# A change to a kernel

A Trainium2 kernel in raw Bass for eight cores. Each change is traced through the code before it is run; then its result is given, and at the end why.

## The inputs

From the reference program:

~~~python
kernel_name = 'mk_recurrent_d1_jaxref_1024_8783a4'
~~~

The reference program's inputs, by name, type and shape, before any split over the cores:

~~~text
L0_attn_x: float32 [8, 4096, 1024]
L0_attn_decay_logit: float32 [1024]
L0_attn_W: float32 [1024, 1024]
L0_attn_b: float32 [1024]
L0_attn_conv_w: float32 [1024, 1, 5]
L0_attn_conv_b: float32 [1024]
L0_ffn_cn_w1: float32 [1024, 1024]
L0_ffn_cn_b1: float32 [1024]
L0_ffn_cn_w2: float32 [1024, 512]
L0_ffn_cn_b2: float32 [512]
L0_ffn_cn_w3: float32 [512, 256]
L0_ffn_cn_b3: float32 [256]
L0_ffn_cn_w4: float32 [256, 1]
L0_ffn_cn_b4: float32 [1]
L0_ffn_gc_w1: float32 [1024, 512]
L0_ffn_gc_b1: float32 [512]
L0_ffn_gc_w2: float32 [512, 256]
L0_ffn_gc_b2: float32 [256]
L0_ffn_gc_w3: float32 [256, 1]
L0_ffn_gc_b3: float32 [1]
L0_ffn_adaptive_range: float32 [1]
~~~

## The kernel

This version passes the check below. Parts that the changes do not touch are left out, as marked.

~~~python
import numpy as np
from contextlib import ExitStack
import concourse.bass as bass
import concourse.mybir as mybir
from concourse.bass_utils import run_bass_kernel_spmd
F32 = mybir.dt.float32
BF16 = mybir.dt.bfloat16
AF = mybir.ActivationFunctionType
ALU = mybir.AluOpType
AX = mybir.AxisListType
P = 128
D = 1024
NCH = D // P
T = 4096
TT = 256
NT = T // TT
NB = T // P
EPS = 1e-5
N_CORES = 8
GROUPS = [(0,), (1,), (2, 3), (4, 5), (6, 7), (8, 9), (10, 11), (12, 13), (14,), (15,)]
def group_of(i):
    return [i in g for g in GROUPS].index(True)
SV_DL = 0
SV_BATT = 8
SV_CONVB = 16
# ... lines 26 to 30 left out
SV_CW = 44
SV_W4 = 84
SV_G3 = 86
SV = 88
def build_nc():
    nc = bass.Bass("TRN2", target_bir_lowering=False)
    xt = nc.dram_tensor("x_t", [NT, P, NCH * TT], F32, kind="ExternalInput").ap()
    xr_h = nc.dram_tensor("x_n", [NT, P, 2 * D], F32, kind="ExternalInput").ap()
    wts_h = nc.dram_tensor("w_ret_t", [4, P, 2 * D], F32, kind="ExternalInput").ap()
    w1_h = nc.dram_tensor("cn_w1", [P, NCH, D], F32, kind="ExternalInput").ap()
    w2_h = nc.dram_tensor("cn_w2", [P, NCH, 512], F32, kind="ExternalInput").ap()
    w3_h = nc.dram_tensor("cn_w3", [P, 4, 256], F32, kind="ExternalInput").ap()
    g1_h = nc.dram_tensor("gc_w1", [P, NCH, 512], F32, kind="ExternalInput").ap()
    g2_h = nc.dram_tensor("gc_w2", [P, 4, 256], F32, kind="ExternalInput").ap()
    sv_h = nc.dram_tensor("svec", [P, SV], F32, kind="ExternalInput").ap()
    sr_h = nc.dram_tensor("srow", [1, 4], F32, kind="ExternalInput").ap()
    yt = nc.dram_tensor("y_t", [NT, P, NCH * TT], F32, kind="ExternalOutput").ap()
    scr = nc.dram_tensor("scr_stats", [NB * 2 * P], F32, kind="Internal").ap()
    uses = [0] * 8
    slot = {}
    held = [None] * 8
    def place(key, bank):
        slot[key] = (bank, uses[bank], held[bank])
        uses[bank] += 1
        held[bank] = key
    held[6] = ("z", 0)
    held[7] = ("z", 1)
    place(("mr", 0), 4)
    place(("mr", 1), 5)
    for j in range(4):
        place(("u", 0, j), (2 * j) % 6)
        place(("v", 0, j), (2 * j + 1) % 6)
    place(("l2", 0, 0, 0), 2)
    place(("l2", 0, 0, 1), 3)
    place(("l3", 0, 0), 4)
    place(("l4", 0, 0), 5)
    for d in range(4):
        place(("a", 0, d), d)
    place("gz", 4)
    place("g1", 5)
    place("g2", 6)
    place("g3", 7)
    for k in range(NT):
        if k > 0:
            place(("a", k, 0), 0)
            place(("a", k, 1), 1)
            place(("a", k, 2), 5)
            place(("a", k, 3), 6)
        place(("l2", k, 1, 0), 2)
        place(("l2", k, 1, 1), 3)
        place(("l3", k, 1), 4)
        place(("l4", k, 1), 7)
        if k + 1 < NT:
            for j in range(4):
                place(("u", k + 1, j), 2 * j)
                place(("v", k + 1, j), 2 * j + 1)
        place(("l2", k, 2, 0), 0)
        place(("l2", k, 2, 1), 1)
        if k + 1 < NT:
            place(("l2", k + 1, 0, 0), 2)
            place(("l2", k + 1, 0, 1), 3)
        place(("l3", k, 2), 4)
        if k + 1 < NT:
            place(("l3", k + 1, 0), 5)
        place(("l4", k, 2), 6)
        if k + 1 < NT:
            place(("l4", k + 1, 0), 7)
    with ExitStack() as ctx:
        e_ = ctx.enter_context
        def sb(name, shape, dt):
            return e_(nc.sbuf_tensor(name, shape, dt))
        def sem(name):
            return e_(nc.semaphore(name))
        wtsb = sb("wtsb", [P, NCH, D], BF16)
# ... lines 105 to 123 left out
        ones_f = sb("ones_f", [P, P], F32)
# ... lines 125 to 129 left out
        stat = sb("stat", [P, NB, 2], F32)
# ... lines 131 to 133 left out
        MR = sb("MR", [P, 512], F32)
# ... lines 135 to 139 left out
        Vs = sb("Vs", [P, NCH, TT], F32)
        h1 = [sb(f"h1_{i}", [P, NCH, TT], BF16) for i in range(2)]
        h2 = [sb(f"h2_{i}", [P, 4, TT], BF16) for i in range(2)]
        h3 = [sb(f"h3_{i}", [P, 2, TT], BF16) for i in range(2)]
# ... lines 144 to 149 left out
        be3 = sb("be3", [P, TT], F32)
        sv_ = [sb(f"sret{i}", [P, NCH * TT], F32) for i in range(2)]
        Zb = sb("Zb", [P, NCH * TT], F32)
        Gb = sb("Gb", [P, NCH * TT], F32)
        xr = [sb(f"xr{i}", [P, NCH * TT], F32) for i in range(2)]
        pb = [e_(nc.psum_tensor(f"pb{i}", [P, 512], F32)) for i in range(8)]
        gw1b = pre[:].rearrange("p a b t -> p (a b t)").bitcast(BF16).rearrange("p (c m) -> p c m", c=NCH)
        ring = [xr[0], xr[1], Zb, Gb, xn[2]]
        z_row = scanb[0:1].rearrange("p c t -> p (c t)")
        spread = scanb[:].rearrange("p c t -> p (c t)")
        ident = Us[:, 0, 0:P]
        def ct(t):
            return t[:].rearrange("p (c t) -> p c t", c=NCH)
        def bl(t):
            return t[:].rearrange("p (b f) -> p b f", b=2)
        s_small = sem("s_small")
        s_w1 = sem("s_w1")
        s_w2 = sem("s_w2")
        s_w3 = sem("s_w3")
        s_g1 = sem("s_g1")
        s_g2 = sem("s_g2")
        s_wst = [sem(f"s_wst{i}") for i in range(2)]
        s_rl = [sem(f"s_rl{i}") for i in range(5)]
        s_x = [sem(f"s_x{i}") for i in range(3)]
        s_mr = sem("s_mr")
        s_scr = sem("s_scr")
        s_xr = [sem(f"s_xr{i}") for i in range(2)]
        s_out = [sem(f"s_out{i}") for i in range(2)]
        s_full = [sem(f"s_full{i}") for i in range(8)]
        s_at = sem("s_at")
        s_set = sem("s_set")
        s_diag = sem("s_diag")
        s_wc = sem("s_wc")
        s_w1n = sem("s_w1n")
        s_id = sem("s_id")
        s_ag = sem("s_ag")
        s_ve = sem("s_ve")
        s_sq = sem("s_sq")
        s_r = sem("s_r")
        s_mrT = sem("s_mrT")
        s_spread = sem("s_spread")
        s_z = sem("s_z")
        s_bn = sem("s_bn")
        s_gd = sem("s_gd")
        s_ga = sem("s_ga")
        s_ln1 = sem("s_ln1")
        s_xn = sem("s_xn")
        s_cast = sem("s_cast")
        s_halo = sem("s_halo")
# ... lines 199 to 217 left out
        def emptied(key):
# ... lines 219 to 223 left out
            if kind == "z":
                return s_gd, 1
            if kind == "mr":
                return s_xn, k + 1
            if kind == "u":
                return s_ku, 4 * k + key[2] + 1
            if kind == "v":
                return s_uv, 4 * k + key[2] + 1
            if kind == "l2":
                return s_h2[key[2]], 4 * k + 2 * key[3] + 2
            if kind == "l3":
                return s_h3[key[2]], 2 * k + 2
            if kind == "l4":
                return s_tk[key[2]], k + 1
            return s_ev, 4 * k + key[2] + 1
        @block.sync
        def _(sync):
            sync.dma_start(out=svec[:], in_=sv_h).then_inc(s_small, 16)
            sync.dma_start(out=srb[:], in_=sr_h.broadcast_to([P, 4])).then_inc(s_small, 16)
            def ring_load(i):
                if i >= 5:
                    sync.wait_ge(s_z, i - 4)
                sync.dma_start(out=ring[i % 5][:], in_=xr_h[i]).then_inc(s_rl[i % 5], 16)
            def x_load(k):
                sync.dma_start(out=xn[k % 3][:], in_=xt[k]).then_inc(s_x[k % 3], 16)
            def w_load(i):
                if i >= 2:
                    sync.wait_ge(s_wc, i - 1)
                sync.dma_start(out=sv_[i % 2][:], in_=wts_h[i]).then_inc(s_wst[i % 2], 16)
            def mr_load(k):
                if k >= 3:
                    sync.wait_ge(s_xn, k)
                sync.wait_ge(s_scr, 128)
                sync.dma_start(out=MR[:], in_=scr[k * 512:(k + 1) * 512].partition_broadcast(P)).then_inc(s_mr, 16)
            ring_load(0)
            x_load(0)
            ring_load(1)
            ring_load(2)
            x_load(1)
            ring_load(3)
            ring_load(4)
            w_load(0)
            w_load(1)
            for i in range(5, 10):
                ring_load(i)
            w_load(2)
            ring_load(10)
            ring_load(11)
            w_load(3)
            for i in range(12, NT):
                ring_load(i)
            for h in range(2):
                sync.wait_ge(s_mrT, h + 1)
                dst = scr[h * 4096:(h + 1) * 4096].rearrange("(j i q) -> i j q", i=4, q=32)
                for i in range(4):
                    sync.dma_start(out=dst[i], in_=mrT[h][32 * i:32 * i + 32, :]).then_inc(s_scr, 16)
            for k in range(NT + 1):
                if k + 2 < NT:
                    if k == 0:
                        sync.wait_ge(s_z, 15)
                    else:
                        sync.wait_ge(s_out3, k)
                    x_load(k + 2)
                    mr_load(k + 2)
                if k < NT:
                    if k < 2:
                        sync.wait_ge(s_z, NT)
                    else:
                        sync.wait_ge(s_out[k % 2], 16 * (k // 2))
                    sync.dma_start(out=xr[k % 2][:], in_=xt[k]).then_inc(s_xr[k % 2], 16)
                if k >= 1:
                    sync.wait_ge(s_fin, k)
                    sync.dma_start(out=yt[k - 1], in_=xr[(k - 1) % 2][:]).then_inc(s_out[(k - 1) % 2], 16)
            sync.wait_ge(s_out[0], 16 * (NT // 2))
            sync.wait_ge(s_out[1], 16 * (NT // 2))
        @block.gpsimd
        def _(pool):
# ... lines 301 to 306 left out
            for i in range(40):
                d = pool.affine_select(
# ... lines 309 to 311 left out
                    base=0, channel_multiplier=-1)
            d.then_inc(s_diag, 1)
            def halo(k):
                if k + 1 < NT:
                    pool.wait_ge(s_xn, k + 2)
                    pool.tensor_copy(out=xnb[k % 2][:, :, TT + 2:TT + 4], in_=ct(xn[(k + 1) % 3])[:, :, 0:2])
                    if k >= 1:
                        pool.wait_ge(s_ev, 4 * k)
                    pool.tensor_copy(out=xnb[(k + 1) % 2][:, :, 0:2],
                                     in_=ct(xn[k % 3])[:, :, TT - 2:TT]).then_inc(s_halo, 1)
                else:
                    pool.wait_ge(s_ev, 4 * (k - 1))
                    pool.memset(xnb[k % 2][:, :, TT + 2:TT + 4], 0.0).then_inc(s_halo, 1)
            pool.memset(xnb[0][:, :, 0:2], 0.0)
            pool.wait_ge(s_r, 2)
            pool.dma_start(out=w2b[:], in_=w2_h).then_inc(s_w2, 16)
            pool.dma_start(out=w3b[:], in_=w3_h).then_inc(s_w3, 16)
            halo(0)
            pool.wait_ge(s_r, 4)
            pool.dma_start(out=gw1b, in_=g1_h).then_inc(s_g1, 16)
            pool.dma_start(out=gw2b[:], in_=g2_h).then_inc(s_g2, 16)
# ... lines 333 to 335 left out
        def _(act):
            act.wait_ge(s_small, 32)
            act.activation(out=a_t[:], in_=svec[:, SV_DL:SV_DL + 8], func=AF.Tanh, scale=0.5).then_inc(s_at, 1)
            def filled(key):
                b, before, _ = slot[key]
                act.wait_ge(s_full[b], before + 1)
                return pb[b]
            def root(g):
                a, b = 2 * GROUPS[g][0], 2 * GROUPS[g][-1] + 2
                act.wait_ge(s_ve, g + 1)
                act.activation(out=sd[:, a:b], in_=sd[:, a:b], func=AF.Sqrt).then_inc(s_sq, 1)
            def cast_x(k):
                act.wait_ge(s_xn, k + 1)
                act.activation(out=xnb[k % 2][:, :, 2:TT + 2], in_=ct(xn[k % 3]), func=AF.Copy).then_inc(s_cast, 1)
            def cast_scan(k):
                act.wait_ge(s_scan, k + 1)
                act.activation(out=svb[:], in_=scanb[:], func=AF.Copy).then_inc(s_sv, 1)
            def gelu_u(k, j):
                bank = filled(("u", k, j))
                for m in (0, 1):
                    act.activation(out=h1[1][:, 2 * j + m, :], in_=bank[:, m * TT:(m + 1) * TT], func=AF.Gelu,
                                   bias=svec[:, SV_B1 + 2 * j + m:SV_B1 + 2 * j + m + 1]).then_inc(s_h1[0], 1)
            def keep_uv(k, j):
                bank = filled(("u", k, j))
                if k >= 1:
                    act.wait_ge(s_pre, 8 * (k - 1) + 4 + j + 1)
                act.activation(out=Us[:, 2 * j:2 * j + 2, :], in_=bank[:].rearrange("p (c t) -> p c t", c=2),
                               func=AF.Copy).then_inc(s_ku, 1)
                bank = filled(("v", k, j))
                act.activation(out=Vs[:, 2 * j:2 * j + 2, :], in_=bank[:].rearrange("p (c t) -> p c t", c=2),
                               func=AF.Copy).then_inc(s_uv, 1)
            def gelu_pre(k, c, j):
                n = 8 * k + 4 * (c - 1) + j
                act.wait_ge(s_pre, n + 1)
                for m in (0, 1):
                    act.activation(out=h1[0][:, 2 * j + m, :], in_=pre[:, n % 4, m, :], func=AF.Gelu,
                                   bias=svec[:, SV_B1 + 2 * j + m:SV_B1 + 2 * j + m + 1]).then_inc(s_h1[c], 1)
            def gelu2(k, c, d):
                bank = filled(("l2", k, c, d))
                for m in (0, 1):
                    e = 2 * d + m
                    act.activation(out=h2[c == 0][:, e, :], in_=bank[:, m * TT:(m + 1) * TT], func=AF.Gelu,
                                   bias=svec[:, SV_B2 + e:SV_B2 + e + 1]).then_inc(s_h2[c], 1)
            def gelu3(k, c):
                bank = filled(("l3", k, c))
                for m in (0, 1):
                    act.activation(out=h3[c == 0][:, m, :], in_=bank[:, m * TT:(m + 1) * TT], func=AF.Gelu,
                                   bias=svec[:, SV_B3 + m:SV_B3 + m + 1]).then_inc(s_h3[c], 1)
            def tanh_k(k, c):
                bank = filled(("l4", k, c))
                act.activation(out=tk[c][:], in_=bank[:, 0:TT], func=AF.Tanh, scale=0.5,
                               bias=half_b[:, 0:1]).then_inc(s_tk[c], 1)
            def evict(k, d):
                bank = filled(("a", k, d))
                if d == 0 and k >= 2:
                    act.wait_ge(s_fin, k - 1)
                for m in (0, 1):
                    e = 2 * d + m
                    a = act.activation(out=ct(sv_[k % 2])[:, e, :], in_=bank[:, m * TT:(m + 1) * TT],
                                       func=AF.Identity, bias=bsum[:, e:e + 1])
                a.then_inc(s_ev, 1)
            def tanh_out(k):
                act.wait_ge(s_out3, k + 1)
                if k >= 1:
                    act.wait_ge(s_fin, k)
                act.activation(out=Gb[:], in_=Zb[:], func=AF.Silu).then_inc(s_tg, 1)
            act.wait_ge(s_set, 1)
            root(0)
            root(1)
            cast_x(0)
            root(2)
            for j in range(4):
                gelu_u(0, j)
                keep_uv(0, j)
                if j == 1:
                    root(3)
            root(4)
            cast_x(1)
            cast_scan(0)
            gelu2(0, 0, 0)
            gelu2(0, 0, 1)
            gelu3(0, 0)
            tanh_k(0, 0)
            for g in range(5, 10):
                root(g)
            evict(0, 0)
            evict(0, 1)
            bank = filled("g1")
            for m in range(4):
                a = act.activation(out=gch1b[:, m:m + 1], in_=bank[:, m:m + 1], func=AF.Gelu,
                                   bias=svec[:, SV_GB1 + m:SV_GB1 + m + 1])
            a.then_inc(s_ga, 1)
            evict(0, 2)
            bank = filled("g2")
            for m in range(2):
                a = act.activation(out=gch2b[:, m:m + 1], in_=bank[:, m:m + 1], func=AF.Gelu,
                                   bias=svec[:, SV_GB2 + m:SV_GB2 + m + 1])
            a.then_inc(s_ga, 1)
            evict(0, 3)
            bank = filled("g3")
            act.activation(out=tgf[:, 0:1], in_=bank[:, 0:1], func=AF.Tanh, scale=0.5,
                           bias=half_b[:, 1:2]).then_inc(s_ga, 1)
            for k in range(NT):
                gelu_pre(k, 1, 0)
                if k >= 1:
                    evict(k, 0)
                gelu_pre(k, 1, 1)
                if k >= 1:
                    evict(k, 1)
                gelu_pre(k, 1, 2)
                gelu_pre(k, 1, 3)
                if k >= 1:
                    evict(k, 2)
                    if k + 1 < NT:
                        cast_x(k + 1)
                gelu2(k, 1, 0)
                gelu2(k, 1, 1)
                gelu3(k, 1)
                if k >= 1:
                    evict(k, 3)
                tanh_k(k, 1)
                if k >= 1:
                    tanh_out(k - 1)
                for j in range(4):
                    if k + 1 < NT:
                        gelu_u(k + 1, j)
# ... lines 462 to 479 left out
        def _(dve):
# ... lines 481 to 487 left out
            for cc in range(2):
                dve.tensor_copy(out=w4b[:, cc, :], in_=svec[:, SV_W4 + cc:SV_W4 + cc + 1].broadcast_to([P, P]))
                dve.tensor_copy(out=gw3b[:, cc, :], in_=svec[:, SV_G3 + cc:SV_G3 + cc + 1].broadcast_to([P, P]))
            dve.memset(ones_f[:], 1.0)
            dve.memset(carry[:], 0.0).then_inc(s_set, 1)
            dve.wait_ge(s_set, 1)
            def stats(g):
                for i in GROUPS[g]:
                    dve.wait_ge(s_rl[i % 5], 16 * (i // 5 + 1))
                    for b in range(2):
                        for h in range(2):
                            n = dve.bn_stats(out=bnst[:, 2 * (i % 2) + b, h, :],
                                             in_=bl(ring[i % 5])[:, b, h * 512:(h + 1) * 512])
                n.then_inc(s_bn, 1)
                dve.wait_ge(s_bn, g + 1)
                for i in GROUPS[g]:
                    for b in range(2):
                        n = dve.bn_aggr(out=stat[:, 2 * i + b, :], in_=bnst[:, 2 * (i % 2) + b, :, :])
                n.then_inc(s_ag, 1)
                dve.wait_ge(s_ag, g + 1)
                a, b = 2 * GROUPS[g][0], 2 * GROUPS[g][-1] + 2
                dve.tensor_scalar(out=sd[:, a:b], in0=stat[:, a:b, 1], scalar1=float(EPS),
                                  scalar2=None, op0=ALU.add).then_inc(s_ve, 1)
            def inverse(g):
                a, b = 2 * GROUPS[g][0], 2 * GROUPS[g][-1] + 2
                dve.wait_ge(s_sq, g + 1)
                dve.reciprocal(out=stat[:, a:b, 1], in_=sd[:, a:b]).then_inc(s_r, 1)
            def turn(h):
                dve.wait_ge(s_r, group_of(8 * h + 7) + 1)
                dve.transpose(out=mrT[h][:],
                              in_=stat[:, 16 * h:16 * h + 16, :].rearrange("p b s -> p (b s)")).then_inc(s_mrT, 1)
            def spread_out(k):
                dve.wait_ge(s_id, 2)
                dve.wait_ge(s_r, group_of(k) + 1)
                for b in range(2):
                    for s in range(2):
                        n = 4 * k + 2 * b + s
                        i = dve.tensor_scalar(out=spread[:, n * P:(n + 1) * P], in0=ident,
                                              scalar1=stat[:, 2 * k + b, s:s + 1], scalar2=None, op0=ALU.mult)
                i.then_inc(s_spread, 1)
            def normalise(k):
                x4 = xn[k % 3][:].rearrange("p (c b q) -> p c b q", c=NCH, b=2)
                if k < 2:
                    dve.wait_ge(s_full[4 + k], slot[("mr", k)][1] + 1)
                    mr4 = pb[4 + k][:].rearrange("p (b s q) -> p b s q", b=2, s=2)
                else:
                    dve.wait_ge(s_mr, 16 * (k - 1))
                    mr4 = MR[:].rearrange("p (b s q) -> p b s q", b=2, s=2)
                dve.wait_ge(s_x[k % 3], 16 * (k // 3 + 1))
                dve.tensor_sub(out=x4, in0=x4,
                               in1=mr4[:, :, 0, :].unsqueeze(1).broadcast_to([P, NCH, 2, P])).then_inc(s_ln1, 1)
                dve.wait_ge(s_ln1, k + 1)
                dve.tensor_mul(out=x4, in0=x4,
                               in1=mr4[:, :, 1, :].unsqueeze(1).broadcast_to([P, NCH, 2, P])).then_inc(s_xn, 1)
            def scan(k):
                dve.wait_ge(s_xn, max(k + 1, 2))
                if k >= 1:
                    dve.wait_ge(s_sv, k)
                    dve.wait_ge(s_car, k)
                for c in range(NCH):
                    s = dve.tensor_tensor_scan(
                        out=scanb[:, c, :], data0=a_s[:, c:c + 1].broadcast_to([P, TT]),
                        data1=ct(xn[k % 3])[:, c, :], initial=carry[:, c:c + 1], op0=ALU.mult, op1=ALU.add)
                s.then_inc(s_scan, 1)
                dve.wait_ge(s_scan, k + 1)
                dve.tensor_copy(out=carry[:], in_=scanb[:, :, TT - 1]).then_inc(s_car, 1)
            def scale_w(i):
                dve.wait_ge(s_wst[i % 2], 16 * (i // 2 + 1))
                for b in range(2):
                    c = 2 * i + b
                    w = dve.tensor_scalar(out=wtsb[:, c, :], in0=bl(sv_[i % 2])[:, b, :],
                                          scalar1=oma[:, c:c + 1], scalar2=None, op0=ALU.mult)
                w.then_inc(s_wc, 1)
            n_kd = [0]
            def settle(inst):
                inst.then_inc(s_kd, 1)
                n_kd[0] += 1
                dve.wait_ge(s_kd, n_kd[0])
            def pair(t):
                return t[:].unsqueeze(1).broadcast_to([P, 2, TT])
            def whole(t):
                return t[:].unsqueeze(1).broadcast_to([P, NCH, TT])
            def coupling(c):
                return dve.tensor_scalar(out=tk[c][:], in0=tk[c][:], scalar1=c1col[:], scalar2=c0col[:],
                                         op0=ALU.mult, op1=ALU.add)
            def cycle1(k):
                dve.wait_ge(s_tk[0], k + 1)
                settle(coupling(0))
                def mul(j):
                    n = 8 * k + j
                    dve.wait_ge(s_uv, 4 * k + j + 1)
                    if k >= 1:
                        dve.wait_ge(s_h1[2], 8 * (k - 1) + 2 * j + 2)
                    dve.tensor_mul(out=pre[:, n % 4, :, :], in0=pair(tk[0]),
                                   in1=Vs[:, 2 * j:2 * j + 2, :]).then_inc(s_pm, 1)
                def add(j):
                    n = 8 * k + j
                    dve.wait_ge(s_pm, n + 1)
                    dve.tensor_add(out=pre[:, n % 4, :, :], in0=pre[:, n % 4, :, :],
                                   in1=Us[:, 2 * j:2 * j + 2, :]).then_inc(s_pre, 1)
# ... lines 588 to 592 left out
            def cycle2(k):
# ... lines 594 to 599 left out
                def mul(j):
                    n = 8 * k + 4 + j
                    dve.wait_ge(s_h1[1], 8 * k + 2 * j + 2)
                    dve.tensor_mul(out=pre[:, n % 4, :, :], in0=pair(al2), in1=Us[:, 2 * j:2 * j + 2, :])
                    dve.tensor_mul(out=Vs[:, 2 * j:2 * j + 2, :], in0=pair(be2),
                                   in1=Vs[:, 2 * j:2 * j + 2, :]).then_inc(s_pm, 1)
                def add(j):
                    n = 8 * k + 4 + j
                    dve.wait_ge(s_pm, n + 1)
                    dve.tensor_add(out=pre[:, n % 4, :, :], in0=pre[:, n % 4, :, :],
                                   in1=Vs[:, 2 * j:2 * j + 2, :]).then_inc(s_pre, 1)
# ... lines 611 to 615 left out
            def rotate(k):
# ... lines 617 to 622 left out
                settle(dve.tensor_add(out=be3[:], in0=be2[:], in1=kt[1][:]))
                dve.tensor_mul(out=ct(Zb), in0=whole(al3), in1=ct(x))
                dve.wait_ge(s_halo, k + 1)
                dve.wait_ge(s_cast, k + 1)
                dve.tensor_mul(out=ct(x), in0=whole(be3), in1=ct(x)).then_inc(s_zm, 1)
                dve.wait_ge(s_zm, k + 1)
                dve.tensor_add(out=ct(Zb)[:, 0:2, :], in0=ct(Zb)[:, 0:2, :], in1=ct(x)[:, 4:6, :])
                dve.tensor_sub(out=ct(Zb)[:, 2:4, :], in0=ct(Zb)[:, 2:4, :], in1=ct(x)[:, 6:8, :])
                dve.tensor_sub(out=ct(Zb)[:, 4:6, :], in0=ct(Zb)[:, 4:6, :], in1=ct(x)[:, 0:2, :])
                dve.tensor_add(out=ct(Zb)[:, 6:8, :], in0=ct(Zb)[:, 6:8, :],
                               in1=ct(x)[:, 2:4, :]).then_inc(s_out3, 1)
            def finish(k):
                dve.wait_ge(s_tg, k + 1)
                dve.wait_ge(s_ev, 4 * k + 4)
                dve.tensor_mul(out=Gb[:], in0=Gb[:], in1=sv_[k % 2][:]).then_inc(s_f2, 1)
                dve.wait_ge(s_f2, k + 1)
                dve.wait_ge(s_xr[k % 2], 16 * (k // 2 + 1))
                dve.tensor_add(out=xr[k % 2][:], in0=Gb[:], in1=xr[k % 2][:]).then_inc(s_fin, 1)
            stats(0)
            inverse(0)
            spread_out(0)
            stats(1)
            inverse(1)
            spread_out(1)
            normalise(0)
            dve.wait_ge(s_w1, 16)
            dve.tensor_scalar(out=w1n[:], in0=w1b[:, 2:6, :], scalar1=-1.0, scalar2=None,
                              op0=ALU.mult).then_inc(s_w1n, 1)
            stats(2)
            inverse(2)
            normalise(1)
            scan(0)
            stats(3)
            inverse(3)
            scale_w(0)
            scale_w(1)
            stats(4)
            inverse(4)
            turn(0)
            stats(5)
            inverse(5)
            scale_w(2)
            stats(6)
            inverse(6)
            scale_w(3)
            for g in range(7, 10):
                stats(g)
                inverse(g)
            turn(1)
            dve.wait_ge(s_r, len(GROUPS))
            settle(dve.tensor_mul(out=rm[:], in0=stat[:, :, 0], in1=stat[:, :, 1]))
            dve.reduce_sum(out=rmsum[:], in_=rm[:], axis=AX.X)
            dve.wait_ge(s_sv, 1)
            dve.wait_ge(s_car, 1)
            dve.wait_ge(s_z, NT)
            for h in range(2):
                i = dve.tensor_copy(out=z_row[:, h * 512:(h + 1) * 512], in_=pb[6 + h][0:1, :])
            i.then_inc(s_gd, 1)
            dve.wait_ge(s_full[4], slot["gz"][1] + 1)
            dve.tensor_scalar(out=gcvb[:], in0=pb[4][:, 0:8], scalar1=pb[4][:, 8:9], scalar2=float(1.0 / T),
                              op0=ALU.subtract, op1=ALU.mult).then_inc(s_gd, 1)
            dve.wait_ge(s_ga, 3)
            settle(dve.tensor_mul(out=tgf[:, 1:2], in0=tgf[:, 0:1], in1=srb[:, 2:3]))
            dve.tensor_scalar(out=c0col[:], in0=tgf[:, 1:2], scalar1=0.7, scalar2=0.1, op0=ALU.mult, op1=ALU.add)
            settle(dve.tensor_scalar(out=c1col[:], in0=srb[:, 2:3], scalar1=0.3, scalar2=None, op0=ALU.mult))
            for k in range(NT):
                cycle1(k)
                if k >= 1:
                    rotate(k - 1)
                cycle2(k)
                if k + 1 < NT:
                    scan(k + 1)
                if k + 2 < NT:
                    normalise(k + 2)
                if k >= 1:
                    finish(k - 1)
# ... lines 699 to 701 left out
        def _(pe):
            def empty(key):
                b, _, before = slot[key]
                if before is not None:
                    pe.wait_ge(*emptied(before))
                return pb[b], s_full[b]
            def z_sum(i):
                pe.wait_ge(s_r, group_of(i) + 1)
                for b in range(2):
                    for h in range(2):
                        n = 2 * i + b
                        m = pe.matmul(out=pb[6 + h][0:1, :], lhsT=stat[:, n, 1:2],
                                      rhs=bl(ring[i % 5])[:, b, h * 512:(h + 1) * 512],
                                      start=(n == 0), stop=(n == NB - 1))
                m.then_inc(s_z, 1)
            def spread_rows(k):
                bank, full = empty(("mr", k))
                pe.wait_ge(s_spread, k + 1)
                for n in range(4):
                    i = pe.matmul(out=bank[:, n * P:(n + 1) * P], lhsT=ones_f[:],
                                  rhs=spread[:, (4 * k + n) * P:(4 * k + n + 1) * P], start=True, stop=True)
                i.then_inc(full, 1)
            def u_net(k, j):
                bank, full = empty(("u", k, j))
                x = xnb[k % 2]
                for m in (0, 1):
                    e = slice((2 * j + m) * P, (2 * j + m + 1) * P)
                    for cc in range(NCH):
                        i = pe.matmul(out=bank[:, m * TT:(m + 1) * TT], lhsT=w1b[:, cc, e],
                                      rhs=x[:, cc, 2:TT + 2], start=(cc == 0), stop=(cc == NCH - 1))
                i.then_inc(full, 1)
            def v_net(k, j):
                bank, full = empty(("v", k, j))
                x = xnb[k % 2]
                for m in (0, 1):
                    e = slice((2 * j + m) * P, (2 * j + m + 1) * P)
                    parts = [(w1b[:, 0, e], 4), (w1b[:, 1, e], 5), (w1n[:, 0, e], 6), (w1n[:, 1, e], 7),
                             (w1n[:, 2, e], 0), (w1n[:, 3, e], 1), (w1b[:, 6, e], 2), (w1b[:, 7, e], 3)]
                    for n, (w, cc) in enumerate(parts):
                        i = pe.matmul(out=bank[:, m * TT:(m + 1) * TT], lhsT=w, rhs=x[:, cc, 2:TT + 2],
                                      start=(n == 0), stop=(n == NCH - 1))
                i.then_inc(full, 1)
            def layer2(k, c):
                for d in range(2):
                    bank, full = empty(("l2", k, c, d))
                    for m in (0, 1):
                        e = 2 * d + m
                        for cc in range(NCH):
                            if e == 0 and cc % 2 == 0:
                                pe.wait_ge(s_h1[c], 8 * k + cc + 2)
                            i = pe.matmul(out=bank[:, m * TT:(m + 1) * TT], lhsT=w2b[:, cc, e * P:(e + 1) * P],
                                          rhs=h1[c == 0][:, cc, :], start=(cc == 0), stop=(cc == NCH - 1))
                    i.then_inc(full, 1)
            def layer3(k, c):
                bank, full = empty(("l3", k, c))
                for m in (0, 1):
                    for cc in range(4):
                        if m == 0 and cc % 2 == 0:
                            pe.wait_ge(s_h2[c], 4 * k + cc + 2)
                        i = pe.matmul(out=bank[:, m * TT:(m + 1) * TT], lhsT=w3b[:, cc, m * P:(m + 1) * P],
                                      rhs=h2[c == 0][:, cc, :], start=(cc == 0), stop=(cc == 3))
                i.then_inc(full, 1)
            def layer4(k, c):
                bank, full = empty(("l4", k, c))
                for cc in range(2):
                    pe.wait_ge(s_h3[c], 2 * k + cc + 1)
                    i = pe.matmul(out=bank[:, 0:TT], lhsT=w4b[:, cc, :], rhs=h3[c == 0][:, cc, :],
                                  start=(cc == 0), stop=(cc == 1))
                i.then_inc(full, 1)
            def attention(k, e):
                key = ("a", k, e // 2)
                bank, full = empty(key) if e % 2 == 0 else (pb[slot[key][0]], s_full[slot[key][0]])
                if e == 0:
                    pe.wait_ge(s_sv, k + 1)
                    pe.wait_ge(s_halo, k + 1)
                o = bank[:, (e % 2) * TT:(e % 2 + 1) * TT]
                for c in range(NCH):
                    pe.matmul(out=o, lhsT=wtsb[:, c, e * P:(e + 1) * P], rhs=svb[:, c, :],
                              start=(c == 0), stop=False)
                for t in range(5):
                    i = pe.matmul(out=o, lhsT=diag[:, e * 5 + t, :], rhs=xnb[k % 2][:, e, t:t + TT],
                                  start=False, stop=(t == 4))
                if e % 2 == 1:
                    i.then_inc(full, 1)
            pe.wait_ge(s_set, 1)
            spread_rows(0)
            z_sum(0)
            spread_rows(1)
            z_sum(1)
            z_sum(2)
            pe.wait_ge(s_w1, 16)
            pe.wait_ge(s_w1n, 1)
            pe.wait_ge(s_cast, 1)
            u_net(0, 0)
            v_net(0, 0)
            u_net(0, 1)
            v_net(0, 1)
            z_sum(3)
            u_net(0, 2)
            v_net(0, 2)
            u_net(0, 3)
            v_net(0, 3)
            for i in range(4, 7):
                z_sum(i)
            pe.wait_ge(s_w2, 16)
            layer2(0, 0)
            pe.wait_ge(s_w3, 16)
            layer3(0, 0)
            layer4(0, 0)
            for i in range(7, 14):
                z_sum(i)
            pe.wait_ge(s_wc, 4)
            pe.wait_ge(s_diag, 1)
            for e in range(4):
                attention(0, e)
            for i in range(14, NT):
                z_sum(i)
            bank, full = empty("gz")
            pe.wait_ge(s_gd, 1)
            for c in range(NCH):
                pe.matmul(out=bank[:, c:c + 1], lhsT=z_row[:, c * P:(c + 1) * P], rhs=ones_f[0:1, 0:1],
                          start=True, stop=True)
            pe.matmul(out=bank[:, 8:9], lhsT=ones_f[:], rhs=rmsum[:], start=True, stop=True).then_inc(full, 1)
            attention(0, 4)
            attention(0, 5)
            bank, full = empty("g1")
            pe.wait_ge(s_gd, 2)
            pe.wait_ge(s_g1, 16)
            for m in range(4):
                for c in range(NCH):
                    i = pe.matmul(out=bank[:, m:m + 1], lhsT=gw1b[:, c, m * P:(m + 1) * P],
                                  rhs=gcvb[:, c:c + 1], start=(c == 0), stop=(c == NCH - 1))
            i.then_inc(full, 1)
            attention(0, 6)
            bank, full = empty("g2")
            pe.wait_ge(s_ga, 1)
            pe.wait_ge(s_g2, 16)
            for m in range(2):
                for c in range(4):
                    i = pe.matmul(out=bank[:, m:m + 1], lhsT=gw2b[:, c, m * P:(m + 1) * P],
                                  rhs=gch1b[:, c:c + 1], start=(c == 0), stop=(c == 3))
            i.then_inc(full, 1)
            attention(0, 7)
            bank, full = empty("g3")
            pe.wait_ge(s_ga, 2)
            for c in range(2):
                i = pe.matmul(out=bank[:, 0:1], lhsT=gw3b[:, c, :], rhs=gch2b[:, c:c + 1],
                              start=(c == 0), stop=(c == 1))
            i.then_inc(full, 1)
            for k in range(NT):
                if k >= 1:
                    for e in range(6):
                        attention(k, e)
                layer2(k, 1)
                if k >= 1:
                    attention(k, 6)
                layer3(k, 1)
                if k >= 1:
                    attention(k, 7)
                layer4(k, 1)
                if k + 1 < NT:
                    pe.wait_ge(s_cast, k + 2)
                    for j in range(4):
                        u_net(k + 1, j)
                        v_net(k + 1, j)
# ... lines 867 to 876 left out
def kernel(**inputs):
    x = np.asarray(inputs["L0_attn_x"], dtype=np.float32)
    W = np.asarray(inputs["L0_attn_W"], dtype=np.float32)
    svec = np.zeros((P, SV), dtype=np.float32)
    def col_layout(v, nch):
        return np.ascontiguousarray(np.asarray(v, dtype=np.float32).reshape(nch, P).T)
# ... lines 883 to 898 left out
    def w_layout(w, nch):
        w = np.asarray(w, np.float32)
        return np.ascontiguousarray(w.reshape(nch, P, w.shape[1]).transpose(1, 0, 2))
# ... lines 902 to 929 left out
~~~

## The check

Each version is built for the chip and then run in the instruction-level simulator with its race detector on. The run must end, and the outputs must be finite and agree with the reference within bounds. A version can fail by a data race, a semaphore race, a deadlock, NaN or inf, wrong values, a read of memory that it has not written, or a refusal by the build. The simulator fills memory that was never written with NaN and refuses most reads of bytes that still belong to an earlier tile.

## Change 1, to the kernel above

~~~diff
--- before.py
+++ after.py
@@ -58,24 +58,21 @@
     place(("mr", 0), 4)
     place(("mr", 1), 5)
     for j in range(4):
-        place(("u", 0, j), (2 * j) % 6)
-        place(("v", 0, j), (2 * j + 1) % 6)
-    place(("l2", 0, 0, 0), 2)
-    place(("l2", 0, 0, 1), 3)
-    place(("l3", 0, 0), 4)
-    place(("l4", 0, 0), 5)
-    for d in range(4):
-        place(("a", 0, d), d)
+        place(("u", 0, j), (2 * j) % 4)
+        place(("v", 0, j), (2 * j + 1) % 4)
+    place(("l2", 0, 0, 0), 0)
+    place(("l2", 0, 0, 1), 1)
+    place(("l3", 0, 0), 2)
+    place(("l4", 0, 0), 3)
     place("gz", 4)
-    place("g1", 5)
-    place("g2", 6)
-    place("g3", 7)
+    place("g1", 2)
+    place("g2", 3)
+    place("g3", 4)
     for k in range(NT):
-        if k > 0:
-            place(("a", k, 0), 0)
-            place(("a", k, 1), 1)
-            place(("a", k, 2), 5)
-            place(("a", k, 3), 6)
+        place(("a", k, 0), 0)
+        place(("a", k, 1), 1)
+        place(("a", k, 2), 5)
+        place(("a", k, 3), 6)
         place(("l2", k, 1, 0), 2)
         place(("l2", k, 1, 1), 3)
         place(("l3", k, 1), 4)
@@ -155,6 +152,8 @@
         pb = [e_(nc.psum_tensor(f"pb{i}", [P, 512], F32)) for i in range(8)]
         gw1b = pre[:].rearrange("p a b t -> p (a b t)").bitcast(BF16).rearrange("p (c m) -> p c m", c=NCH)
         ring = [xr[0], xr[1], Zb, Gb, xn[2]]
+        wst = [sv_[0], sv_[1], xr[1], Zb]
+        zacc = h1[0][:].rearrange("p c t -> p (c t)").bitcast(F32)
         z_row = scanb[0:1].rearrange("p c t -> p (c t)")
         spread = scanb[:].rearrange("p c t -> p (c t)")
         ident = Us[:, 0, 0:P]
@@ -168,7 +167,7 @@
         s_w3 = sem("s_w3")
         s_g1 = sem("s_g1")
         s_g2 = sem("s_g2")
-        s_wst = [sem(f"s_wst{i}") for i in range(2)]
+        s_wst = [sem(f"s_wst{i}") for i in range(4)]
         s_rl = [sem(f"s_rl{i}") for i in range(5)]
         s_x = [sem(f"s_x{i}") for i in range(3)]
         s_mr = sem("s_mr")
@@ -189,6 +188,7 @@
         s_mrT = sem("s_mrT")
         s_spread = sem("s_spread")
         s_z = sem("s_z")
+        s_za = sem("s_za")
         s_bn = sem("s_bn")
         s_gd = sem("s_gd")
         s_ga = sem("s_ga")
@@ -243,13 +243,18 @@
             def ring_load(i):
                 if i >= 5:
                     sync.wait_ge(s_z, i - 4)
+                    if i >= 6:
+                        sync.wait_ge(s_za, (i - 4) // 2)
                 sync.dma_start(out=ring[i % 5][:], in_=xr_h[i]).then_inc(s_rl[i % 5], 16)
             def x_load(k):
                 sync.dma_start(out=xn[k % 3][:], in_=xt[k]).then_inc(s_x[k % 3], 16)
             def w_load(i):
-                if i >= 2:
-                    sync.wait_ge(s_wc, i - 1)
-                sync.dma_start(out=sv_[i % 2][:], in_=wts_h[i]).then_inc(s_wst[i % 2], 16)
+                if i == 2:
+                    sync.wait_ge(s_z, 12)
+                    sync.wait_ge(s_za, 6)
+                if i == 3:
+                    sync.wait_ge(s_z, 13)
+                sync.dma_start(out=wst[i][:], in_=wts_h[i]).then_inc(s_wst[i], 16)
             def mr_load(k):
                 if k >= 3:
                     sync.wait_ge(s_xn, k)
@@ -257,21 +262,13 @@
                 sync.dma_start(out=MR[:], in_=scr[k * 512:(k + 1) * 512].partition_broadcast(P)).then_inc(s_mr, 16)
             ring_load(0)
             x_load(0)
-            ring_load(1)
-            ring_load(2)
+            for i in range(1, 10):
+                ring_load(i)
             x_load(1)
-            ring_load(3)
-            ring_load(4)
-            w_load(0)
-            w_load(1)
-            for i in range(5, 10):
+            for i in range(10, NT):
                 ring_load(i)
-            w_load(2)
-            ring_load(10)
-            ring_load(11)
-            w_load(3)
-            for i in range(12, NT):
-                ring_load(i)
+            for i in range(4):
+                w_load(i)
             for h in range(2):
                 sync.wait_ge(s_mrT, h + 1)
                 dst = scr[h * 4096:(h + 1) * 4096].rearrange("(j i q) -> i j q", i=4, q=32)
@@ -281,6 +278,7 @@
                 if k + 2 < NT:
                     if k == 0:
                         sync.wait_ge(s_z, 15)
+                        sync.wait_ge(s_za, 7)
                     else:
                         sync.wait_ge(s_out3, k)
                     x_load(k + 2)
@@ -288,6 +286,8 @@
                 if k < NT:
                     if k < 2:
                         sync.wait_ge(s_z, NT)
+                        sync.wait_ge(s_za, NT // 2)
+                        sync.wait_ge(s_wc, 4)
                     else:
                         sync.wait_ge(s_out[k % 2], 16 * (k // 2))
                     sync.dma_start(out=xr[k % 2][:], in_=xt[k]).then_inc(s_xr[k % 2], 16)
@@ -410,7 +410,6 @@
                 if j == 1:
                     root(3)
             root(4)
-            cast_x(1)
             cast_scan(0)
             gelu2(0, 0, 0)
             gelu2(0, 0, 1)
@@ -418,41 +417,33 @@
             tanh_k(0, 0)
             for g in range(5, 10):
                 root(g)
-            evict(0, 0)
-            evict(0, 1)
             bank = filled("g1")
             for m in range(4):
                 a = act.activation(out=gch1b[:, m:m + 1], in_=bank[:, m:m + 1], func=AF.Gelu,
                                    bias=svec[:, SV_GB1 + m:SV_GB1 + m + 1])
             a.then_inc(s_ga, 1)
-            evict(0, 2)
             bank = filled("g2")
             for m in range(2):
                 a = act.activation(out=gch2b[:, m:m + 1], in_=bank[:, m:m + 1], func=AF.Gelu,
                                    bias=svec[:, SV_GB2 + m:SV_GB2 + m + 1])
             a.then_inc(s_ga, 1)
-            evict(0, 3)
             bank = filled("g3")
             act.activation(out=tgf[:, 0:1], in_=bank[:, 0:1], func=AF.Tanh, scale=0.5,
                            bias=half_b[:, 1:2]).then_inc(s_ga, 1)
             for k in range(NT):
                 gelu_pre(k, 1, 0)
-                if k >= 1:
-                    evict(k, 0)
+                evict(k, 0)
                 gelu_pre(k, 1, 1)
-                if k >= 1:
-                    evict(k, 1)
+                evict(k, 1)
                 gelu_pre(k, 1, 2)
                 gelu_pre(k, 1, 3)
-                if k >= 1:
-                    evict(k, 2)
-                    if k + 1 < NT:
-                        cast_x(k + 1)
+                evict(k, 2)
+                if k + 1 < NT:
+                    cast_x(k + 1)
                 gelu2(k, 1, 0)
                 gelu2(k, 1, 1)
                 gelu3(k, 1)
-                if k >= 1:
-                    evict(k, 3)
+                evict(k, 3)
                 tanh_k(k, 1)
                 if k >= 1:
                     tanh_out(k - 1)
@@ -512,6 +503,16 @@
                 a, b = 2 * GROUPS[g][0], 2 * GROUPS[g][-1] + 2
                 dve.wait_ge(s_sq, g + 1)
                 dve.reciprocal(out=stat[:, a:b, 1], in_=sd[:, a:b]).then_inc(s_r, 1)
+            def z_part(i):
+                x = bl(ring[i % 5])[:, 1, :]
+                dve.wait_ge(s_r, group_of(i) + 1)
+                if i == 1:
+                    dve.tensor_scalar(out=zacc, in0=x, scalar1=stat[:, 2 * i + 1, 1:2], scalar2=None,
+                                      op0=ALU.mult).then_inc(s_za, 1)
+                else:
+                    dve.wait_ge(s_za, i // 2)
+                    dve.scalar_tensor_tensor(out=zacc, in0=x, scalar=stat[:, 2 * i + 1, 1:2], in1=zacc,
+                                             op0=ALU.mult, op1=ALU.add).then_inc(s_za, 1)
             def turn(h):
                 dve.wait_ge(s_r, group_of(8 * h + 7) + 1)
                 dve.transpose(out=mrT[h][:],
@@ -540,7 +541,9 @@
                 dve.tensor_mul(out=x4, in0=x4,
                                in1=mr4[:, :, 1, :].unsqueeze(1).broadcast_to([P, NCH, 2, P])).then_inc(s_xn, 1)
             def scan(k):
-                dve.wait_ge(s_xn, max(k + 1, 2))
+                dve.wait_ge(s_xn, k + 1)
+                if k == 0:
+                    dve.wait_ge(s_full[5], slot[("mr", 1)][1] + 1)
                 if k >= 1:
                     dve.wait_ge(s_sv, k)
                     dve.wait_ge(s_car, k)
@@ -552,10 +555,10 @@
                 dve.wait_ge(s_scan, k + 1)
                 dve.tensor_copy(out=carry[:], in_=scanb[:, :, TT - 1]).then_inc(s_car, 1)
             def scale_w(i):
-                dve.wait_ge(s_wst[i % 2], 16 * (i // 2 + 1))
+                dve.wait_ge(s_wst[i], 16)
                 for b in range(2):
                     c = 2 * i + b
-                    w = dve.tensor_scalar(out=wtsb[:, c, :], in0=bl(sv_[i % 2])[:, b, :],
+                    w = dve.tensor_scalar(out=wtsb[:, c, :], in0=bl(wst[i])[:, b, :],
                                           scalar1=oma[:, c:c + 1], scalar2=None, op0=ALU.mult)
                 w.then_inc(s_wc, 1)
             n_kd = [0]
@@ -644,43 +647,43 @@
             stats(1)
             inverse(1)
             spread_out(1)
+            z_part(1)
             normalise(0)
             dve.wait_ge(s_w1, 16)
             dve.tensor_scalar(out=w1n[:], in0=w1b[:, 2:6, :], scalar1=-1.0, scalar2=None,
                               op0=ALU.mult).then_inc(s_w1n, 1)
-            stats(2)
-            inverse(2)
-            normalise(1)
-            scan(0)
-            stats(3)
-            inverse(3)
-            scale_w(0)
-            scale_w(1)
-            stats(4)
-            inverse(4)
-            turn(0)
-            stats(5)
-            inverse(5)
-            scale_w(2)
-            stats(6)
-            inverse(6)
-            scale_w(3)
-            for g in range(7, 10):
+            for g in range(2, 5):
                 stats(g)
                 inverse(g)
+                z_part(GROUPS[g][1])
+                if g == 3:
+                    scan(0)
+            turn(0)
+            for g in range(5, 8):
+                stats(g)
+                inverse(g)
+                z_part(GROUPS[g][1])
+            normalise(1)
+            stats(8)
+            inverse(8)
+            stats(9)
+            inverse(9)
+            z_part(15)
             turn(1)
             dve.wait_ge(s_r, len(GROUPS))
             settle(dve.tensor_mul(out=rm[:], in0=stat[:, :, 0], in1=stat[:, :, 1]))
             dve.reduce_sum(out=rmsum[:], in_=rm[:], axis=AX.X)
             dve.wait_ge(s_sv, 1)
             dve.wait_ge(s_car, 1)
-            dve.wait_ge(s_z, NT)
+            dve.wait_ge(s_z, NT + 1)
             for h in range(2):
                 i = dve.tensor_copy(out=z_row[:, h * 512:(h + 1) * 512], in_=pb[6 + h][0:1, :])
             i.then_inc(s_gd, 1)
             dve.wait_ge(s_full[4], slot["gz"][1] + 1)
             dve.tensor_scalar(out=gcvb[:], in0=pb[4][:, 0:8], scalar1=pb[4][:, 8:9], scalar2=float(1.0 / T),
                               op0=ALU.subtract, op1=ALU.mult).then_inc(s_gd, 1)
+            for i in range(4):
+                scale_w(i)
             dve.wait_ge(s_ga, 3)
             settle(dve.tensor_mul(out=tgf[:, 1:2], in0=tgf[:, 0:1], in1=srb[:, 2:3]))
             dve.tensor_scalar(out=c0col[:], in0=tgf[:, 1:2], scalar1=0.7, scalar2=0.1, op0=ALU.mult, op1=ALU.add)
@@ -707,12 +710,12 @@
                 return pb[b], s_full[b]
             def z_sum(i):
                 pe.wait_ge(s_r, group_of(i) + 1)
-                for b in range(2):
+                for b in range(2 - i % 2):
                     for h in range(2):
                         n = 2 * i + b
                         m = pe.matmul(out=pb[6 + h][0:1, :], lhsT=stat[:, n, 1:2],
                                       rhs=bl(ring[i % 5])[:, b, h * 512:(h + 1) * 512],
-                                      start=(n == 0), stop=(n == NB - 1))
+                                      start=(n == 0), stop=False)
                 m.then_inc(s_z, 1)
             def spread_rows(k):
                 bank, full = empty(("mr", k))
@@ -789,6 +792,7 @@
             spread_rows(1)
             z_sum(1)
             z_sum(2)
+            z_sum(3)
             pe.wait_ge(s_w1, 16)
             pe.wait_ge(s_w1n, 1)
             pe.wait_ge(s_cast, 1)
@@ -796,34 +800,32 @@
             v_net(0, 0)
             u_net(0, 1)
             v_net(0, 1)
-            z_sum(3)
+            z_sum(4)
+            z_sum(5)
             u_net(0, 2)
             v_net(0, 2)
             u_net(0, 3)
             v_net(0, 3)
-            for i in range(4, 7):
+            for i in range(6, 10):
                 z_sum(i)
             pe.wait_ge(s_w2, 16)
             layer2(0, 0)
             pe.wait_ge(s_w3, 16)
             layer3(0, 0)
             layer4(0, 0)
-            for i in range(7, 14):
+            for i in range(10, NT):
                 z_sum(i)
-            pe.wait_ge(s_wc, 4)
-            pe.wait_ge(s_diag, 1)
-            for e in range(4):
-                attention(0, e)
-            for i in range(14, NT):
-                z_sum(i)
+            pe.wait_ge(s_za, NT // 2)
+            for h in range(2):
+                m = pe.matmul(out=pb[6 + h][0:1, :], lhsT=ones_f[:, 0:1], rhs=zacc[:, h * 512:(h + 1) * 512],
+                              start=False, stop=True)
+            m.then_inc(s_z, 1)
             bank, full = empty("gz")
             pe.wait_ge(s_gd, 1)
             for c in range(NCH):
                 pe.matmul(out=bank[:, c:c + 1], lhsT=z_row[:, c * P:(c + 1) * P], rhs=ones_f[0:1, 0:1],
                           start=True, stop=True)
             pe.matmul(out=bank[:, 8:9], lhsT=ones_f[:], rhs=rmsum[:], start=True, stop=True).then_inc(full, 1)
-            attention(0, 4)
-            attention(0, 5)
             bank, full = empty("g1")
             pe.wait_ge(s_gd, 2)
             pe.wait_ge(s_g1, 16)
@@ -832,7 +834,6 @@
                     i = pe.matmul(out=bank[:, m:m + 1], lhsT=gw1b[:, c, m * P:(m + 1) * P],
                                   rhs=gcvb[:, c:c + 1], start=(c == 0), stop=(c == NCH - 1))
             i.then_inc(full, 1)
-            attention(0, 6)
             bank, full = empty("g2")
             pe.wait_ge(s_ga, 1)
             pe.wait_ge(s_g2, 16)
@@ -841,23 +842,21 @@
                     i = pe.matmul(out=bank[:, m:m + 1], lhsT=gw2b[:, c, m * P:(m + 1) * P],
                                   rhs=gch1b[:, c:c + 1], start=(c == 0), stop=(c == 3))
             i.then_inc(full, 1)
-            attention(0, 7)
             bank, full = empty("g3")
             pe.wait_ge(s_ga, 2)
             for c in range(2):
                 i = pe.matmul(out=bank[:, 0:1], lhsT=gw3b[:, c, :], rhs=gch2b[:, c:c + 1],
                               start=(c == 0), stop=(c == 1))
             i.then_inc(full, 1)
+            pe.wait_ge(s_wc, 4)
+            pe.wait_ge(s_diag, 1)
             for k in range(NT):
-                if k >= 1:
-                    for e in range(6):
-                        attention(k, e)
+                for e in range(6):
+                    attention(k, e)
                 layer2(k, 1)
-                if k >= 1:
-                    attention(k, 6)
+                attention(k, 6)
                 layer3(k, 1)
-                if k >= 1:
-                    attention(k, 7)
+                attention(k, 7)
                 layer4(k, 1)
                 if k + 1 < NT:
                     pe.wait_ge(s_cast, k + 2)
~~~

### Trace

1. Hunks, in the diff's order.
   - `place`: the k=0 keys move. u/v go to banks 0-3, l2 to 0/1, l3 to 2, l4 to 3, g1 to 2, g2 to 3, g3 to 4. `a(0,d)` joins the k loop on 0, 1, 5, 6.
   - Names: `wst` (four buffers) and `zacc` (an fp32 view of `h1[0]`). `s_wst` becomes four semaphores; `s_za` is new.
   - sync: `ring_load`, `w_load`, the load order, the x_load(2) wait and the `xr` wait.
   - ACT: `cast_x(1)` is dropped from the prologue and `evict(0, ·)` moves into the k loop.
   - DVE: `z_part` is new, `scan` waits differ, `scale_w` uses `wst`, the prologue is reordered, and the wait becomes `s_z, NT + 1`.
   - PE: `z_sum` skips b=1 for odd i, z_sums move, closing matmuls over `zacc` are added, and attention(0, ·) moves into the k loop.

2. Banks. Bank 0 now serves u(0,0), u(0,2), l2(0,0,0), a(0,0). Bank 2 serves u(0,1), u(0,3), l3(0,0), g1, l2(0,1,0). Bank 4 serves mr0, gz, g3, l3(0,1). Bank 5 serves mr1, a(0,2). Bank 6 serves z0, a(0,3). PE issues the keys of each bank in that same order, so the `before` counts match. For l2(0,0,0), bank 0 has `before` = 2, so `filled` needs `s_full[0]` = 3. The previous holder is u(0,2), whose release is `s_ku` 3. ACT raises that after both reads of the bank, because `keep_uv` follows `gelu_u` in a strict FIFO. The returns for "gz", "g1", "g2" and "g3" in `emptied` are left out and not guessed.

3. `zacc`. h1[0] is [128, 8, 256] bf16, 4096 bytes a partition, so 1024 fp32. `x = bl(ring)[:, 1, :]` is 1024 wide as well. `z_part(1)` writes it before any read. Does `gelu_pre(0,1,0)` overwrite it too early? It needs `s_pre`, which DVE raises in the k loop, past `dve.wait_ge(s_z, NT + 1)`; the closing matmul that reads `zacc` raises the 17th count. That closes it. The operands are fp32 SBUF on VectorE with a [P,1] scalar, and fp32 in the matmul with a [1,512] output of one bank.

4. `s_za` counts. z_part runs for 1, 3, 5, 7, 9, 11, 13, 15, eight in all, which equals `NT // 2`. The wait `i // 2` for i=3 is 1, for i=15 is 7, each the prior total. Each wait sits between two accumulates on the same engine, which the Trainium skill's VectorE page asks for, since its DRAIN does not make a read-after-write safe.

5. `ring_load` reuse. Load 6 overwrites chunk 1: `s_z` 2 and `s_za` 1. Load 8 overwrites chunk 3: `s_z` 4, `s_za` 2. Load 15 overwrites chunk 10, which no z_part reads: `s_z` 11 and `s_za` 5. PE's z_sums are in index order, so `s_z` i-4 names chunk i-5. The reuse is ordered. w_load(2) into xr[1] waits for chunk 11 (`s_z` 12, `s_za` 6). w_load(3) into Zb waits for chunk 12 (`s_z` 13). Both hold.

6. `scan(0)` now runs before normalise(1). It overwrites `scanb`, which `spread` aliases. Is PE still reading spread? `dve.wait_ge(s_full[5], slot[("mr", 1)][1] + 1)` is 1, raised by spread_rows(1), the later of the two. MATMULs finish in order. Closed.

7. The prologue's cross-engine progress, by hand.
   - DVE: stats(0), inverse(0) after root(0), spread_out(0); the same for group 1; z_part(1); normalise(0) gives `s_xn` 1.
   - ACT: root(0), root(1), cast_x(0), root(2). DVE inverse(2) gives `s_r` 3.
   - PE: spread_rows, z_sum(0) to z_sum(3), where chunks 2 and 3 are group 2 and need `s_r` 3. Then u/v(0,0) and u/v(0,1).
   - ACT: gelu_u/keep_uv for j=0, 1, then root(3). DVE inverse(3) gives `s_r` 4; z_part(5), scan(0).
   - PE: z_sum(4), z_sum(5) need `s_r` 4. Then u/v(0,2) and u/v(0,3).
   - ACT: j=2, 3, then root(4), then cast_scan(0) on `s_scan` 1. DVE inverse(4) gives `s_r` 5.

8. The next PE block is `for i in range(6, 10): z_sum(i)`. z_sum(6) and z_sum(7) belong to GROUPS[4]=(6,7) and need `s_r` 5, so they pass. z_sum(8) belongs to GROUPS[5]=(8,9), so `pe.wait_ge(s_r, group_of(i) + 1)` needs 6.

   Who gives the sixth `s_r`? In the printed code only `inverse(g)`, once each; inverse(5) waits `dve.wait_ge(s_sq, g + 1)`, so 6. `s_sq` is raised by `root`, and root(5) lies in `for g in range(5, 10): root(g)`.

   On ACT that loop comes after `cast_scan(0)`, `gelu2(0, 0, 0)`, `gelu2(0, 0, 1)`, `gelu3(0, 0)` and `tanh_k(0, 0)`. The change did not move it.

   gelu2(0,0,0) calls `filled(("l2", 0, 0, 0))`, which waits `s_full[0]` ≥ 3. The third increment is layer2(0,0)'s, and PE issues layer2(0,0) after z_sum(9).

9. Does anything else break that ring? PE executes its waits in program order, so layer2(0,0) cannot pass z_sum(8). ACT's queue is in order, so root(5) cannot pass gelu2. DVE is stopped in inverse(5), after stats(5). `s_full[0]` has received two counts, from u(0,0) and u(0,2). In the old code the block before layer2(0,0) was `range(4, 7)`, whose last chunk 6 needs only `s_r` 5, from root(4); that is where the old order stayed clear of it. The cycle is PE z_sum(8) → DVE inverse(5) → ACT root(5) → ACT gelu2(0,0,0) → PE layer2(0,0), which is behind z_sum(8).

10. Can the loads matter? Chunks 8 and 9 need `s_z` 4 and 5 and `s_za` 2, all present by then, so stats(5) runs; the stop is purely at `s_sq`. It does not depend on timing.

11. Remaining places. The odd-chunk z_sum leaves b=1 to `zacc`; chunk 0's `start=(n == 0)` still opens each bank, and the closing `start=False` adds to it, so that sum is right. scale_w moved after gcvb, with PE waiting `s_wc` 4 only after g3; g3 does not need `s_wc`. `xr` loads wait `s_wc` 4, keeping wst[2] intact. None of these is reached.

12. Weighing. No unordered access appeared in the part that runs before the stop, and the new operands of steps 3 and 4 look legal. The wait cycle of steps 8 and 9 holds on every schedule and comes before any output. The forecast is a deadlock in the prologue, with PE held at z_sum(8), DVE at inverse(5) and ACT at gelu2(0,0,0).

Verdict before the run: it deadlocks (chance of passing: 2 in 100).

### Result

The version deadlocked.

~~~text
DeadlockException: Deadlock detected!
simulate(): machine quiescent with 5 timeline(s) still parked — deadlock:
  Core 0: DVE waits for ACT, ACT waits for PE, PE waits for DVE.
  Core 0: DVE is stuck at I-2288 (EventSemaphore, just before kernel.py:505): s_sq (Sem140) is 5 and must be >= 6. ACT I-418 (Activation, kernel.py:346) would add 1, but comes 12 instructions after I-406, where ACT is stuck; 4 more instructions would add to it.
  Core 0: ACT is stuck at I-406 (EventSemaphore, just before kernel.py:377): s_full0 (Sem124) is 2 and must be >= 3. PE I-4070 (Matmult, kernel.py:755) would add 1, but comes 29 instructions after I-4041, where PE is stuck; 47 more instructions would add to it.
  Core 0: PE is stuck at I-4041 (EventSemaphore, just before kernel.py:716): s_r (Sem141) is 5 and must be >= 6. DVE I-2289 (Reciprocal, kernel.py:505) would add 1, but comes 1 instruction after I-2288, where DVE is stuck; 4 more instructions would add to it.
  Core 0: SP is stuck at I-78 (EventSemaphore, just before kernel.py:248): s_z (Sem144) is 8 and must be >= 9. PE I-4045 (Matmult, kernel.py:716) would add 1, but comes 4 instructions after I-4041, where PE is stuck; 8 more instructions would add to it.
  Core 0: PL is stuck at I-295 (EventSemaphore, just before kernel.py:317): s_xn (Sem150) is 1 and must be >= 2. DVE I-2341 (TensorTensor, kernel.py:541) would add 1, but comes 53 instructions after I-2288, where DVE is stuck; 14 more instructions would add to it.
~~~

## Trying a fix

Steps 8 and 9 found this ring: DVE has s_sq 5 of 6, ACT s_full0 2 of 3, PE s_r 5 of 6 at z_sum(8). SP and Pool wait behind it. Only z_sums needing at most s_r 5 may precede layer2(0, 0), so chunks 8 and 9 must follow layer4(0, 0).

~~~diff
--- before.py
+++ after.py
@@ -807,5 +807,5 @@
             u_net(0, 3)
             v_net(0, 3)
-            for i in range(6, 10):
+            for i in range(6, 8):
                 z_sum(i)
             pe.wait_ge(s_w2, 16)
@@ -814,5 +814,5 @@
             layer3(0, 0)
             layer4(0, 0)
-            for i in range(10, NT):
+            for i in range(8, NT):
                 z_sum(i)
             pe.wait_ge(s_za, NT // 2)
~~~

PE now reaches layer2, layer3 and layer4 with s_r at 5, so ACT passes tanh_k(0, 0) and reaches root(5). The z_sums keep index order and s_z a total of 17, so ring_load counts still name the same chunks. Loads 12 and 13 need s_z 8 and 9, which do not wait on those loads. The remaining risk is a fault hidden in the later, previously unreached part: attention(0, ·), scale_w, or the left-out returns of emptied. Chance of passing: 86 in 100.

The patched version passed the check.

The run confirms that the ring is gone and that the late part, with the left-out returns of `emptied`, passes; the patched version was not run on a chip. It cures the fault and gives up only the place of z_sum(8) and z_sum(9) before `layer2(0, 0)`. The cause's "must follow layer4(0, 0)" holds only for ACT's printed order: root(5)'s place there is the other end to mend.

## Why change 1 failed

Each stuck engine waits for an increment that stands later in the in-order stream of another stuck engine, as the message and the code's waits show. Before the change, `range(4, 7)` ended with a chunk whose root stood ahead of gelu2(0,0,0). The Trainium skill's page Debugging Trainium Hangs lists an unsatisfiable set of semaphore waits as a cause of hangs, so a chip would hang too (not run).

The trace in hindsight. The forecast of the deadlock was right, and steps 8 and 9 decided it. One remark is false: step 11 ends with "None of these is reached", but the message has `s_z` at 8, so z_sum(0) to z_sum(7) had run, with chunk 0's `start` and the odd chunks 1, 3, 5 and 7; the closing matmuls, scale_w and the `xr` loads were not reached. The verdict did not rest on it. The result confirms step 10: DVE is stuck at `s_sq`, not at a load, and SP's stop is load 13's wait, a follower of the ring. Step 2 left the gz, g1, g2 and g3 returns of `emptied` open, and the verdict did not rest on them either. The patched version, which keeps the rest of the change, bears out steps 3 to 6 and the rest of step 11 in the simulator.

To carry over. When work is moved earlier in one in-order engine's stream, follow each wait it brings back through the producing engines, and check that no producer there stands behind a wait on something the moved work now precedes.
